# Pacing of the GpSimd embedding gathers: first-half gathers tied to PE front-end progress, later halves indexed by gather count

A Trainium2 kernel in raw Bass, reviewed for correctness before it was run.

## The reference

~~~python
import numpy as np
import jax
import jax.numpy as jnp
def _softmax(x, axis=-1):
    return jax.nn.softmax(x, axis=axis)
def _gelu(x):
    return jax.nn.gelu(x, approximate=True)
def _silu(x):
    return jax.nn.silu(x)
def _sigmoid(x):
    return jax.nn.sigmoid(x)
def _layernorm(x, axis=-1, eps=1e-05):
    m = jnp.mean(x, axis=axis, keepdims=True)
    v = jnp.var(x, axis=axis, keepdims=True)
    return (x - m) / jnp.sqrt(v + eps)
def _scatter_add(tgt, idx, src, axis=0):
    return tgt.at[idx].add(src)
def _segment_sum(src, seg, n):
    return jax.ops.segment_sum(src, seg, n)
kernel_name = 'mk_dlrm_tower_d1_rec_r8_2d8ee4'
def setup_inputs(seed: int=0):
    np.random.seed(seed)
    _w = jnp.asarray
    def _rec_inputs():
        import jax
        import jax.numpy as jnp
        _tk = jax.random.key(seed)
        dense_ctx = jax.random.normal(jax.random.fold_in(_tk, 190), (2048, 16), jnp.float32)
        ids = jnp.stack([jax.random.randint(jax.random.fold_in(_tk, 200 + f), (2048,), 0, v, jnp.int32) for f, v in enumerate([12500, 1250, 1250, 125000, 1000, 1250, 12500, 1000, 12500, 125000, 1000, 12500, 1250, 1000, 125000, 1000])], axis=1)
        tbl_0 = 0.05 * jax.random.normal(jax.random.fold_in(_tk, 500 + 0), (12500, 16), jnp.float32)
        tbl_1 = 0.05 * jax.random.normal(jax.random.fold_in(_tk, 500 + 1), (1250, 16), jnp.float32)
        tbl_2 = 0.05 * jax.random.normal(jax.random.fold_in(_tk, 500 + 2), (1250, 16), jnp.float32)
        tbl_3 = 0.05 * jax.random.normal(jax.random.fold_in(_tk, 500 + 3), (125000, 16), jnp.float32)
        tbl_4 = 0.05 * jax.random.normal(jax.random.fold_in(_tk, 500 + 4), (1000, 16), jnp.float32)
        tbl_5 = 0.05 * jax.random.normal(jax.random.fold_in(_tk, 500 + 5), (1250, 16), jnp.float32)
        tbl_6 = 0.05 * jax.random.normal(jax.random.fold_in(_tk, 500 + 6), (12500, 16), jnp.float32)
        tbl_7 = 0.05 * jax.random.normal(jax.random.fold_in(_tk, 500 + 7), (1000, 16), jnp.float32)
        tbl_8 = 0.05 * jax.random.normal(jax.random.fold_in(_tk, 500 + 8), (12500, 16), jnp.float32)
        tbl_9 = 0.05 * jax.random.normal(jax.random.fold_in(_tk, 500 + 9), (125000, 16), jnp.float32)
        tbl_10 = 0.05 * jax.random.normal(jax.random.fold_in(_tk, 500 + 10), (1000, 16), jnp.float32)
        tbl_11 = 0.05 * jax.random.normal(jax.random.fold_in(_tk, 500 + 11), (12500, 16), jnp.float32)
        tbl_12 = 0.05 * jax.random.normal(jax.random.fold_in(_tk, 500 + 12), (1250, 16), jnp.float32)
        tbl_13 = 0.05 * jax.random.normal(jax.random.fold_in(_tk, 500 + 13), (1000, 16), jnp.float32)
        tbl_14 = 0.05 * jax.random.normal(jax.random.fold_in(_tk, 500 + 14), (125000, 16), jnp.float32)
        tbl_15 = 0.05 * jax.random.normal(jax.random.fold_in(_tk, 500 + 15), (1000, 16), jnp.float32)
        _rk = jax.random.fold_in(_tk, 7)
        r_x0 = -0.000233584 + 0.999828 * jax.random.normal(jax.random.fold_in(_rk, 101), (2048, 39, 16), jnp.float32)
        W_top1 = 0.0606339 * jax.random.normal(jax.random.fold_in(_tk, 801), (272, 512), jnp.float32)
        W_top2 = 0.0441942 * jax.random.normal(jax.random.fold_in(_tk, 802), (512, 256), jnp.float32)
        W_top3 = 0.0625 * jax.random.normal(jax.random.fold_in(_tk, 803), (256, 1), jnp.float32)
        b_top1 = jnp.zeros((512,), jnp.float32)
        b_top2 = jnp.zeros((256,), jnp.float32)
        return (dense_ctx, ids, tbl_0, tbl_1, tbl_2, tbl_3, tbl_4, tbl_5, tbl_6, tbl_7, tbl_8, tbl_9, tbl_10, tbl_11, tbl_12, tbl_13, tbl_14, tbl_15, r_x0, W_top1, b_top1, W_top2, b_top2, W_top3)
    dense_ctx, ids, tbl_0, tbl_1, tbl_2, tbl_3, tbl_4, tbl_5, tbl_6, tbl_7, tbl_8, tbl_9, tbl_10, tbl_11, tbl_12, tbl_13, tbl_14, tbl_15, r_x0, W_top1, b_top1, W_top2, b_top2, W_top3 = _rec_inputs()
    def _L0_rec_setup():
        import jax, jax.numpy as jnp
        import numpy as np
        B, S, F, D, K = (1024, 16, 39, 16, 16)
        key = jax.random.key(seed)
        k1, k2, k3, k4, k5 = jax.random.split(key, 5)
        xl = jax.random.normal(k1, (B, S, D), dtype=jnp.float32)
        x0 = jax.random.normal(k2, (B, F, D), dtype=jnp.float32)
        w = jnp.broadcast_to(jnp.eye(D, dtype=jnp.float32), (K, D, D)) + 0.02 * jax.random.normal(k3, (K, D, D), dtype=jnp.float32)
        alpha = jnp.ones((S * F, K), dtype=jnp.float32) + 0.02 * jax.random.normal(k4, (S * F, K), dtype=jnp.float32)
        hv = jnp.ones((K, D, 1), dtype=jnp.float32) + 0.02 * jax.random.normal(k5, (K, D, 1), dtype=jnp.float32)
        return {'xl': xl, 'x0': x0, 'w': w, 'alpha': alpha, 'hv': hv}
    _L0_rec_all = _L0_rec_setup()
    _L0_rec_in = {k: v for k, v in _L0_rec_all.items() if k in ('w', 'alpha', 'hv')}
    del _L0_rec_all
    return {'dense_ctx': dense_ctx, 'ids': ids, 'tbl_0': tbl_0, 'tbl_1': tbl_1, 'tbl_2': tbl_2, 'tbl_3': tbl_3, 'tbl_4': tbl_4, 'tbl_5': tbl_5, 'tbl_6': tbl_6, 'tbl_7': tbl_7, 'tbl_8': tbl_8, 'tbl_9': tbl_9, 'tbl_10': tbl_10, 'tbl_11': tbl_11, 'tbl_12': tbl_12, 'tbl_13': tbl_13, 'tbl_14': tbl_14, 'tbl_15': tbl_15, 'r_x0': r_x0, 'W_top1': W_top1, 'b_top1': b_top1, 'W_top2': W_top2, 'b_top2': b_top2, 'W_top3': W_top3, 'L0_rec_w': _L0_rec_in['w'], 'L0_rec_alpha': _L0_rec_in['alpha'], 'L0_rec_hv': _L0_rec_in['hv']}
def reference(dense_ctx, ids, tbl_0, tbl_1, tbl_2, tbl_3, tbl_4, tbl_5, tbl_6, tbl_7, tbl_8, tbl_9, tbl_10, tbl_11, tbl_12, tbl_13, tbl_14, tbl_15, r_x0, W_top1, b_top1, W_top2, b_top2, W_top3, L0_rec_w, L0_rec_alpha, L0_rec_hv):
    import jax
    import jax.numpy as jnp
    def _L0_rec_ref(xl, x0, w, alpha, hv):
        import jax, jax.numpy as jnp
        import numpy as np
        B, S, F, D, K = (1024, 16, 39, 16, 16)
        b, s, d = xl.shape
        f = x0.shape[1]
        A = jnp.repeat(x0, s, axis=1)
        Bm = jnp.repeat(xl, f, axis=2).reshape(b, s * f, d)
        out = jnp.einsum('bnh,bnd,nk,khd,kd->bkh', A, Bm, alpha, w, hv[..., 0])
        return out
    e = jnp.stack([tbl_0[ids[:, 0]], tbl_1[ids[:, 1]], tbl_2[ids[:, 2]], tbl_3[ids[:, 3]], tbl_4[ids[:, 4]], tbl_5[ids[:, 5]], tbl_6[ids[:, 6]], tbl_7[ids[:, 7]], tbl_8[ids[:, 8]], tbl_9[ids[:, 9]], tbl_10[ids[:, 10]], tbl_11[ids[:, 11]], tbl_12[ids[:, 12]], tbl_13[ids[:, 13]], tbl_14[ids[:, 14]], tbl_15[ids[:, 15]]], axis=1)
    z = _L0_rec_ref(e, r_x0, L0_rec_w, L0_rec_alpha, L0_rec_hv)
    z = z.reshape(z.shape[0], -1)
    h = jnp.concatenate([z, dense_ctx], axis=1)
    h = jnp.maximum(h @ W_top1 + b_top1, 0.0)
    h = jnp.maximum(h @ W_top2 + b_top2, 0.0)
    y = h @ W_top3
    return y
_drawn_inputs = setup_inputs
def setup_inputs(seed=0):
    import zlib
    import numpy as np
    out = dict(_drawn_inputs(seed))
    spreads = {'b_top1': (0.0, 0.1), 'b_top2': (0.0, 0.1)}
    factors = {}
    for name, (base, spread) in spreads.items():
        noise = np.random.default_rng([zlib.crc32(name.encode()), seed]).standard_normal(out[name].shape)
        drawn = base * np.exp(spread * noise) if base else spread * noise
        out[name] = jnp.asarray(drawn.astype(out[name].dtype))
    for name, factor in factors.items():
        out[name] = (out[name] * factor).astype(out[name].dtype)
    return out
~~~

## The kernel before

This version passed the check below.

Parts that the change does not touch are left out, as marked.

~~~python
from contextlib import ExitStack
import concourse.bass as bass
from concourse import mybir
B, F, S, D, K = 2048, 39, 16, 16, 16
P = 128
HB = 256
NH = B // HB
CH = 2 * HB
NCH = B // CH
UNITS = 2 * ((F + 7) // 8)
BT = CH // P
NT = B // P
FT = (F + 7) // 8
HP = D // 2
QH = HP // 2
CW = 8
ZW = 2 * K
H1, H2 = 512, 256
VOCAB = [12500, 1250, 1250, 125000, 1000, 1250, 12500, 1000, 12500, 125000, 1000, 12500, 1250, 1000, 125000, 1000]
TP = 125
HOT = [4, 1, 2, 5, 12, 7, 10, 13, 15]
N_FIRST = 4
N_LAST = 7
KT = {f: VOCAB[f] // TP for f in HOT}
KT_AT = {f: sum(KT[g] for g in HOT[:n]) for n, f in enumerate(HOT)}
KT_ALL = sum(KT.values())
PACKS = [HOT[:N_FIRST], HOT[N_FIRST:]]
TABLE_LOADS = [[(0, 112), (112, TP)], [(0, TP)]]
PACK_K = [sum(KT[f] for f in pack) for pack in PACKS]
SIZES = [(0, 1, 8), (1, 5, 10), (5, 9, 8)]
assert all(KT[f] == size for lo, hi, size in SIZES for f in HOT[lo:hi])
SIZE_OF = {f: n for n, (lo, hi, _) in enumerate(SIZES) for f in HOT[lo:hi]}
SUMS = [[1, 2, 4, 5], [7, 10, 13, 12, 15]]
SUM_RUNS = [[(0, 2, 2, 3)], [(0, 3, 1, 3), (3, 2, 1, 3)]]
LAST_RUNS = [SUM_RUNS[0], [(0, 2, 1, 3), (3, 1, 1, 1)]]
SUM_W = 5 * D
def end_hot(n):
    return N_LAST if n == NH - 1 else len(HOT)
def hot_with(k, lo, hi):
    having = [j for j in range(lo, hi) if KT[HOT[j]] > k]
    assert having == list(range(having[0], having[-1] + 1))
    return having[0], having[-1] + 1
UH = FT
UNIT_OF = [0, 1, 4, 2, 3]
FILL_OF = [0, 0, 1, 2, 2]
FILL_STEPS = [[0, 1], [2], [3, 4]]
FILL_BLOCKS = [[0, 1], [4], [2, 3]]
X_TILES = 3
STEP_TILE = [0, 0, 1, 2, 2]
LAST_STEP = [1, 2, 4]
TILE_LOADS = [1, 2, 1]
TILE_ROWS = [32, 16, 32]
TILE_AT = [0, 64, 32]
X_ROWS = sum(TILE_ROWS)
NX = 5
NPROD = 4
NPLANE = 9
Y_TILES, QT = 4, 32
GATHERED = [[[f for f in fs if f not in HOT[:end_hot(n)]] for fs in ([0, 1, 2, 3, 4, 5, 6], [13, 14, 15], [7, 8, 9, 10, 11, 12])] for n in range(NH)]
FILL_PACK = [max([p for p, pack in enumerate(PACKS[:2]) for f in pack if f < top]) for top in (7, 16, 16)]
def _windows():
    found = []
    for ft in range(FT):
        fs = range(8 * ft, min(8 * ft + 8, F))
        found.append(next((base, inner) for base in range(S * D) for inner in range(4, 9)
                          if all(0 <= 256 * f // F - (base + 13 * (f % 8 // 2) + inner * (f % 2))
                                 and (256 * f + 255) // F - (base + 13 * (f % 8 // 2) + inner * (f % 2)) < CW
                                 for f in fs)))
    return found
WINDOWS = _windows()
def window_start(f):
    base, inner = WINDOWS[f // 8]
    return base + 13 * (f % 8 // 2) + inner * (f % 2)
EC = max(window_start(f) for f in range(8 * FT)) + CW
assert max(window_start(f) for f in range(16)) + CW <= 7 * D and min(window_start(f) for f in range(32, F)) >= 13 * D
AT_IDENT, AT_H_MASK, AT_K_MASK, AT_ROW = 0, P, 3 * P, 3 * P + K
N_CONSTS = AT_ROW + len(SIZES)
STEPS = UH * NH
BEFORE = -1
PLANES = {}
for _lo, _hi in [(0, N_FIRST), (N_FIRST, len(HOT))]:
    for _k in range(max(KT[f] for f in HOT[_lo:_hi])):
        PLANES.setdefault(BEFORE, []).append((0, *hot_with(_k, _lo, _hi), _k))
PLANES[0] = [PLANES[BEFORE].pop()]
KEEPS = {}
for _n in range(1, NH):
    _steps = range(1, 3) if _n == 1 else range(4, 7) if _n == 2 else range(7, 11) if _n == 3 else range(UH * (_n - 1) - 4, UH * (_n - 1) + 1)
    _most = max(KT.values())
    for _k in range(_most):
        PLANES.setdefault(_steps[_k * len(_steps) // _most], []).append((_n, *hot_with(_k, 0, end_hot(_n)), _k))
    KEEPS[_steps[-1] + (1 if _n == 1 else 2)] = _n
ALL_PLANES = [plane for s in sorted(PLANES) for plane in PLANES[s]]
PLANE_AT = {(n, lo, k): at for at, (n, lo, hi, k) in enumerate(ALL_PLANES)}
PLANES_BY = {n: max(at for at, plane in enumerate(ALL_PLANES) if plane[0] == n) + 1 for n in range(NH)}
FIRST_PLANES = sum(n == 0 and lo < N_FIRST for n, lo, hi, k in ALL_PLANES)
def kept_at(n, p):
    return p + 1 if n == 0 else n + 2
PE_IDS = 4
JOBS = {BEFORE: [("ids", n, j) for n in range(2) for j in range(0, len(HOT), 2)]}
for _n in range(2, PE_IDS):
    for _j in range(0, len(HOT), 2):
        JOBS.setdefault(2 * _n - 3 + _j // 5, []).append(("ids", _n, _j))
FIRST_JOBS = N_FIRST // 2
IDS_JOBS = (len(HOT) + 1) // 2
for _n in range(NH):
    for _t, _job in [(0, ("l1", _n, 0)), (1, ("l1", _n, 1)), (2, ("l2", _n, 0)), (4, ("l2", _n, 1)), (5, ("l3", _n, 0))]:
        JOBS.setdefault(min(UH * (_n + 1) + _t, STEPS), []).append(_job)
for _s in range(UH, STEPS + 1):
    JOBS.get(_s, []).sort(key=lambda job: job[1])
ALL_JOBS = [job for s in sorted(JOBS) for job in JOBS[s]]
JOB_AT = {job: n for n, job in enumerate(ALL_JOBS)}
def last_ids(n):
    return max(JOB_AT[job] for job in JOB_AT if job[:2] == ("ids", n))
IDLE_TURNS = {(0, 1): 4, (0, 2): 10, (1, 0): 10}
CONTRACTS = {2: [0, 1], 3: [2], 4: [3], 5: [4]}
for _n in range(1, NH):
    CONTRACTS[UH * _n + 3] = [UH * _n, UH * _n + 1, UH * _n + 2]
    CONTRACTS[UH * _n + 5] = [UH * _n + 3, UH * _n + 4]
GATHERS_AFTER = [-1, 1, 2]
IDS_REL = {UH * (n - 1) - 7: n for n in range(PE_IDS, NH)}
def x0_loads(tile):
    return sum(TILE_LOADS[was % X_TILES] for was in range(tile % NX, tile + 1, NX))
CB = 8
CW1, CX = H1 // CB, B // CB
def program(nc, t):
    fp32, bf16, fp16, i32 = mybir.dt.float32, mybir.dt.bfloat16, mybir.dt.float16, mybir.dt.int32
    ALU, ACT = mybir.AluOpType, mybir.ActivationFunctionType
    AX = mybir.AxisListType
    ctx = ExitStack()
    with ctx:
        def sb(name, shape, dt):
            return ctx.enter_context(nc.sbuf_tensor(name, shape, dt))
        def sem(name):
            return ctx.enter_context(nc.semaphore(name))
        banks = [ctx.enter_context(nc.psum_tensor(f"bank{n}", [P, 512], fp32)) for n in range(8)]
        win_bank, o_bank, z_bank, t_bank = banks[0:3], banks[3:5], banks[5], banks[6:8]
        consts = sb("consts", [P, N_CONSTS], fp32)
        ident = consts[:, AT_IDENT:AT_IDENT + P]
        h8_mask = consts[:, AT_H_MASK:AT_H_MASK + 2]
        h4_mask = sb("h4_mask", [P, 2], fp32)
        k_mask = consts[:, AT_K_MASK:AT_K_MASK + K]
        alpha = sb("alpha", [P, FT, K], fp32)
        row_of = sb("row_of", [P, len(SIZES)], fp32)
        id8 = sb("id8", [len(HOT), len(HOT)], fp32)
        alpha_r = sb("alpha_r", [P, 2, FT, K], fp32)
        alpha_p = sb("alpha_p", [P, FT, 3, 3 * K], bf16)
        w_hv = sb("w_hv", [P, 2, D + 1], fp32)
        v_dk = sb("v_dk", [P, 2, D], fp32)
        v_diag = sb("v_diag", [P, 2, 2 * P], fp32)
        m_w = sb("m_w", [P, UH, 2 * P], fp32)
        table = sb("table", [TP, KT_ALL, D], fp32)
        parts = sb("parts", [TP, KT_ALL, 3, D], bf16)
        ids_all = sb("ids_all", [P, NT, S], i32)
        ids_half = sb("ids_half", [len(HOT), B], fp16)
        pick = sb("pick", [len(HOT), len(HOT)], fp16)
        ids_b = sb("ids_b", [P, 2, len(HOT), HB], fp16)
        onehot = sb("onehot", [TP, NPLANE, len(HOT), HB], bf16)
        e = sb("e", [P, NT, EC], fp32)
        e_cols = sb("e_cols", [P, 2, 2, UH * P], fp32)
        x0 = sb("x0", [P, NX, HP * HB], fp32)
        warm = sb("warm", [P, 2], fp32)
        prod = sb("prod", [P, NPROD, HP * HB], fp32)
        spare = prod[:].rearrange("p a c -> p (a c)")
        n_win = FT * D // 2 * P // 2
        at_win = 2 * HP * HB
        windows_c = spare[:, at_win:at_win + n_win].bitcast(bf16).rearrange("p (g d c) -> p g d c", g=FT, d=D // 2)
        assert at_win + n_win <= NPROD * HP * HB
        first_rest = [prod[0:TP, 1, n * PACK_K[0] * D:(n + 1) * PACK_K[0] * D].rearrange("p (k d) -> p k d", d=D) for n in range(2)]
        zeros = sb("zeros", [P, 512], bf16)
        neg_ident = sb("neg_ident", [TP, TP], bf16)
        tower = sb("tower", [P, 10 * HB], fp32)
        h1 = tower[:, 0:4 * HB].rearrange("p (a c) -> p a c", a=H1 // P)
        h2 = tower[:, 4 * HB:6 * HB].rearrange("p (a c) -> p a c", a=H2 // P)
        z_t = tower[:, 6 * HB:10 * HB].rearrange("p (n a c) -> p n a c", n=2, a=2)
        ids_hot = tower[0:len(HOT), 0:B].bitcast(i32)
        ab_t = tower[:, 0:2 * FT * P].rearrange("p (s m) -> p s m", s=2)
        ctx_x = sb("ctx_x", [32 + D, B], fp32)
        ctx_w = sb("ctx_w", [32 + D, H1], fp32)
        w1_z = sb("w1_z", [P, 2, H1], fp32)
        w2 = sb("w2", [P, H1 // P, H2], fp32)
        b_w3 = sb("b_w3", [P, (H1 + 2 * H2) // P], fp32)
        b1, b2, w3 = b_w3[:, 0:H1 // P], b_w3[:, H1 // P:(H1 + H2) // P], b_w3[:, (H1 + H2) // P:]
        w3_col = sb("w3_col", [P, H2 // P, QT], fp32)
        y_rows = sb("y_rows", [P, 2, HB // Y_TILES], fp32)
# ... lines 185 to 218 left out
        zeros_set = sem("zeros_set")
        ab_summed = sem("ab_summed")
        alpha_cleared = sem("alpha_cleared")
        ab_t_kept = sem("ab_t_kept")
        m_summed = sem("m_summed")
        m_kept = sem("m_kept")
        hot_made = sem("hot_made")
        hot_used = sem("hot_used")
        rows_kept = sem("rows_kept")
        e_spread = sem("e_spread")
        win_turned = sem("win_turned")
        prod_made = sem("prod_made")
        z_summed = sem("z_summed")
        z_kept = sem("z_kept")
        t_filled = sem("t_filled")
        t_emptied = sem("t_emptied")
        N_TOWER_LOADS, N_CTX_LOADS = 2, 4
        block = ctx.enter_context(nc.Block())
        ab_bank = [win_bank[1], win_bank[1], win_bank[2], win_bank[2], win_bank[2]]
        M_SUMS = [([4], win_bank[1]), ([0, 1], z_bank), ([2, 3], win_bank[2])]
        ab_at, in_bank = [0, P, 0, P, 2 * P], [2, 2, 5, 5, 5]
        _first_k = KT[HOT[N_FIRST]]
        TABLES_LEFT = [(slice(KT_AT[HOT[N_FIRST]], KT_AT[HOT[N_FIRST]] + _first_k), o_bank[1][0:TP, 0:_first_k * D].rearrange("p (k d) -> p k d", d=D)),
# ... lines 242 to 246 left out
        def _(sp):
            def load_x0(tile):
                n, j = divmod(tile, X_TILES)
                row = n * X_ROWS + TILE_AT[j]
                if tile >= NX:
                    was_n, was_j = divmod(tile - NX, X_TILES)
                    sp.wait_ge(prod_made, was_n * UH + LAST_STEP[was_j] + 1)
                loads = TILE_LOADS[j]
                for i in range(loads):
                    sp.dma_start(x0[i:P:loads, tile % NX, :], t["x0"][row:row + TILE_ROWS[j], :].unsqueeze(1).to_broadcast(
                        [TILE_ROWS[j], P // (TILE_ROWS[j] * loads), HP * HB])).then_inc(in_x0[tile % NX], 16)
            def load_table(p):
                for f in PACKS[p]:
                    rows = t[f"tbl_{f}"].rearrange("(r k) d -> r (k d)", r=TP)
                    for lo, hi in TABLE_LOADS[p]:
                        sp.dma_start(table[lo:hi, KT_AT[f]:KT_AT[f] + KT[f], :].rearrange("r k d -> r (k d)"), rows[lo:hi, :]
                                     ).then_inc(in_table[p], 16)
            def load_ids(n):
                sp.wait_ge(hot_made, PLANES_BY[n - 2])
                sp.dma_start(ids_b[:, n % 2, :, :].rearrange("p f b -> p (f b)"), ids_rows[n].rearrange("f b -> (f b)").unsqueeze(0)
                             .to_broadcast([P, len(HOT) * HB])).then_inc(in_ids_b[n], 16)
            def load_ctx():
                rows = t["w1_ctx"].rearrange("(r a) c -> r a c", a=CB)
                for at in (0, 32):
                    sp.dma_start(ctx_x[at:at + D, :].rearrange("r (a c) -> r a c", a=CB), rows[:, :, CW1:]).then_inc(in_ctx, 16)
                    sp.dma_start(ctx_w[at:at + D, :].rearrange("r (a c) -> r a c", a=CB), rows[:, :, 0:CW1]).then_inc(in_ctx, 16)
            def store_y(n):
                sp.wait_ge(t_emptied, JOB_AT["l3", n, 0] + 1)
                sp.dma_start(t["out"][n].rearrange("(q b) -> q b", q=Y_TILES), y_rows[0:P:QT, n % 2, :]).then_inc(y_stored[n % 2], 16)
            ids = t["ids"].rearrange("(t p) f -> p t f", p=P)
            sp.dma_start(ids_all[:, 0:2, :], ids[:, 0:2, :]).then_inc(in_ids_0, 16)
            load_table(0)
            sp.dma_start(consts[:], t["consts"]).then_inc(in_consts, 16)
            sp.dma_start(w_hv[:], t["w_hv"].rearrange("(a p) h -> p a h", p=P)).then_inc(in_w_hv, 16)
            load_table(1)
            load_x0(0)
            sp.dma_start(ids_all[:, 2:, :], ids[:, 2:, :]).then_inc(in_ids, 16)
            sp.dma_start(h4_mask[:], t["consts"][0:P:2, AT_H_MASK:AT_H_MASK + 2].unsqueeze(0).to_broadcast([2, P // 2, 2])).then_inc(in_h4, 16)
            sp.wait_ge(gathered[0][0], 16 * 2 * len(GATHERED[0][0]))
            load_x0(1)
            sp.wait_ge(gathered[0][1], 16 * 2 * len(GATHERED[0][1]))
            load_x0(2)
            sp.wait_ge(gathered[0][2], 16 * 2 * len(GATHERED[0][2]))
            sp.dma_start(b_w3[:], t["b_w3"]).then_inc(in_b_w3, 16)
            load_x0(3)
            sp.wait_ge(prod_made, 2)
            load_ctx()
            sp.dma_start(w1_z[:], t["w1_z"].rearrange("(a p) n -> p a n", p=P)).then_inc(in_tower, 16)
            sp.wait_ge(prod_made, 4)
            load_x0(4)
            sp.dma_start(w2[:], t["w2"].rearrange("(a p) n -> p a n", p=P)).then_inc(in_tower, 16)
            sp.wait_ge(ids_cast, 2)
            sp.dma_start(ids_rows.rearrange("n f b -> f n b"), ids_half[:].rearrange("f (n b) -> f n b", b=HB)).then_inc(ids_stored, 16)
            sp.wait_ge(ids_stored, 16)
            for tile in range(NX, X_TILES * NH):
                if tile % X_TILES == 0 and PE_IDS - 1 <= tile // X_TILES < NH - 1:
                    load_ids(tile // X_TILES + 1)
                load_x0(tile)
                if tile >= 4 * X_TILES and tile % X_TILES == 0:
                    store_y(tile // X_TILES - 4)
            for n in range(NH - 4, NH):
                store_y(n)
            for n in range(2):
                sp.wait_ge(y_stored[n], 16 * NH // 2)
        @block.gpsimd
        def _(pool):
            pool.wait_ge(in_ids_0, 16)
            for n in range(NH):
                if n == 1:
                    pool.wait_ge(in_ids, 16)
                for j in range(3):
                    if UH * (n - 1) + GATHERS_AFTER[j] > 0:
                        pool.wait_ge(prod_made, UH * (n - 1) + GATHERS_AFTER[j])
                    for f in GATHERED[n][j]:
                        for tile in range(2 * n, 2 * n + 2):
                            nc.gpsimd.indirect_dma_start(
                                out=e[:, tile, f * D:(f + 1) * D], out_offset=None, in_=t[f"tbl_{f}"][:, :],
                                in_offset=bass.IndirectOffsetOnAxis(ap=ids_all[:, tile, f:f + 1], axis=0)
                            ).then_inc(gathered[n][j], 16)
        @block.vector
        def _(dve):
            def make_plane(n, lo, hi, k):
                if k == 0 and n == 0 and lo == 0:
                    dve.wait_ge(t_emptied, FIRST_JOBS)
                elif k == 0 and n < PE_IDS:
                    dve.wait_ge(t_emptied, last_ids(n) + 1)
                elif k == 0:
                    dve.wait_ge(ids_rel, n - PE_IDS + 1)
                at = PLANE_AT[n, lo, k]
                if at >= NPLANE:
                    dve.wait_ge(hot_used, at - NPLANE + 1)
                nc.vector.tensor_scalar(onehot[:, at % NPLANE, lo:hi, :], ids_b[0:TP, n % 2, lo:hi, :],
                                        float(k), None, ALU.is_equal).then_inc(hot_made, 1)
            def keep_rows(n, packs):
                dve.wait_ge(hot_used, FIRST_PLANES if (n, packs) == (0, [0]) else PLANES_BY[n])
                for p in packs:
                    for first, places, fields, apart in (SUM_RUNS if n < NH - 1 else LAST_RUNS)[p]:
                        src = bass.AP(o_bank[p], first * D, [[512, P], [3 * SUM_W, 2], [fields * D, places], [1, fields * D], [SUM_W, 3]])
                        dst = bass.AP(e, 2 * n * EC + SUMS[p][first] * D, [[NT * EC, P], [EC, 2], [apart * D, places], [1, fields * D]])
                        made = nc.vector.tensor_reduce(dst, src, AX.X, ALU.add)
                made.then_inc(rows_kept, 1)
            def split_off(n):
                ks = slice(0, PACK_K[0])
                dve.wait_ge(table_split, n + 1)
                nc.vector.tensor_tensor(first_rest[n], table[:, ks, :] if n == 0 else first_rest[0], parts[:, ks, n, :],
                                        ALU.subtract).then_inc(first_left, 1)
            nc.vector.memset(zeros[:], 0.0).then_inc(zeros_set, 1)
            nc.vector.memset(warm[:], 0.0).then_inc(warm_set, 1)
            nc.vector.memset(e[:, :, S * D:], 0.0).then_inc(padded, 1)
            nc.vector.memset(w3_col[:], 0.0).then_inc(w3_cleared, 1)
            nc.vector.memset(alpha_p[:], 0.0).then_inc(alpha_cleared, 1)
            dve.wait_ge(in_id8, 16)
            nc.vector.tensor_copy(pick[:], id8[:]).then_inc(pick_made, 1)
            dve.wait_ge(in_ids_hot, 16)
            nc.vector.tensor_scalar(ids_half[:, 0:HB], ids_hot[:, 0:HB], 2048.0, None, ALU.min).then_inc(ids_cast, 1)
            nc.vector.tensor_scalar(ids_half[:, HB:], ids_hot[:, HB:], 2048.0, None, ALU.min).then_inc(ids_cast, 1)
            dve.wait_ge(in_alpha, 16)
            dve.wait_ge(alpha_cleared, 1)
            for n in range(3):
                src = alpha[:] if n == 0 else alpha_r[:, n - 1, :, :]
                if n > 0:
                    dve.wait_ge(alpha_rest, n)
                nc.vector.tensor_copy(alpha_p[:, :, n, K:2 * K], src).then_inc(alpha_split, 1)
                if n < 2:
                    dve.wait_ge(alpha_split, n + 1)
                    nc.vector.tensor_tensor(alpha_r[:, n, :, :], src, alpha_p[:, :, n, K:2 * K], ALU.subtract).then_inc(alpha_rest, 1)
            for n, plane in enumerate(PLANES[BEFORE][:FIRST_PLANES]):
                make_plane(*plane)
                if n in (1, 3):
                    split_off(n // 2)
                elif n == 4:
                    dve.wait_ge(in_consts, 16)
                    nc.vector.tensor_scalar(neg_ident[:], ident[0:TP, 0:TP], -1.0, None, ALU.mult).then_inc(neg_made, 1)
            dve.wait_ge(v_made, 1)
            for a in range(2):
                made = nc.vector.tensor_tensor(
                    v_diag[:, a, :].rearrange("p (g k h) -> p g k h", g=HP, k=K),
                    v_dk[:, a, :].rearrange("p (g h) -> p g h", g=HP).unsqueeze(2).to_broadcast([P, HP, K, 2]),
                    k_mask.unsqueeze(1).unsqueeze(3).to_broadcast([P, HP, K, 2]), ALU.mult)
            made.then_inc(v_spread, 1)
            for n, plane in enumerate(PLANES[BEFORE][FIRST_PLANES:]):
                if n == 2:
                    keep_rows(0, [0])
                make_plane(*plane)
            def multiply(s):
                n, g = divmod(s, UH)
                tile = n * X_TILES + STEP_TILE[g]
                j = FILL_OF[g]
                dve.wait_ge(in_x0[tile % NX], 16 * x0_loads(tile))
                dve.wait_ge(win_turned, fill_at(n, j) + 1)
                if s >= NPROD:
                    dve.wait_ge(z_summed, s - NPROD + 1)
                elif s == 1:
                    dve.wait_ge(table_split, 3)
                elif s > 1:
                    dve.wait_ge(ab_summed, FT - 3 + s)
                at = FILL_STEPS[j].index(g) * HB
                nc.vector.tensor_tensor(
                    prod[:, s % NPROD, :].rearrange("p (q b) -> p q b", q=HP), x0[:, tile % NX, :].rearrange("p (q b) -> p q b", q=HP),
                    win_bank[j][:, at:at + HB].unsqueeze(1).to_broadcast([P, HP, HB]), ALU.mult).then_inc(prod_made, 1)
            for s in range(STEPS):
                multiply(s)
# ... lines 409 to 419 left out
        def _(act):
            def empty(job):
# ... lines 422 to 424 left out
                if kind == "ids":
                    if n >= 2 and m == 0:
                        act.wait_ge(hot_made, PLANES_BY[n - 2])
                    hi = min(m + 2, len(HOT))
                    for row, (first, end, _) in enumerate(SIZES):
                        cols = range(max(m, first), min(hi, end))
                        if len(cols) > 0:
                            made = nc.scalar.activation(ids_b[0:TP, n % 2, cols[0]:cols[-1] + 1, :].rearrange("p f b -> p (f b)"),
                                                        src[0:TP, (cols[0] - m) * HB:(cols[-1] + 1 - m) * HB],
                                                        ACT.Identity, bias=row_of[0:TP, row:row + 1])
                elif kind == "l1":
                    for i in range(2):
                        block = m + 2 * i
                        made = nc.scalar.activation(h1[:, block, :], src[:, i * HB:(i + 1) * HB], ACT.Relu, bias=b1[:, block:block + 1])
                elif kind == "l2":
                    made = nc.scalar.activation(h2[:, m, :], src[:, 0:HB], ACT.Relu, bias=b2[:, m:m + 1])
                else:
# ... lines 442 to 445 left out
            def spread_e(n, j):
# ... lines 447 to 449 left out
                if n >= 2:
                    act.wait_ge(win_turned, fill_at(n - 2, j) + 1)
                if n == 0 and j == 1:
                    act.wait_ge(padded, 1)
                for ft in FILL_BLOCKS[j]:
                    base, inner = WINDOWS[ft]
                    for lo in range(2):
                        src = bass.AP(e, 2 * n * EC + base + inner * lo, [[NT * EC, P], [EC, 2], [13, 4], [0, 2], [1, CW]])
                        dst = bass.AP(e_cols, n % 2 * 2 * UH * P + ft * P + 2 * CW * lo,
                                      [[4 * UH * P, P], [UH * P, 2], [4 * CW, 4], [CW, 2], [1, CW]])
                        made = nc.scalar.copy(dst, src)
                made.then_inc(e_spread, 1)
# ... lines 462 to 468 left out
            def keep_ab(ft):
                act.wait_ge(ab_summed, in_bank[ft])
                if ft == 0:
                    act.wait_ge(ids_cast, 2)
# ... lines 473 to 486 left out
            def keep_z(n):
                act.wait_ge(z_summed, UH * (n + 1))
                nc.scalar.copy(z_t[:, n % 2, :, :].rearrange("p a c -> p (a c)"), z_bank[:]).then_inc(z_kept, 1)
            def cut_m(n, mask):
# ... lines 491 to 517 left out
            keep_part(0, 2)
            for ft in range(FT):
                keep_ab(ft)
            keep_part(1, 0)
# ... lines 522 to 534 left out
            for s in range(STEPS):
                n, g = divmod(s, UH)
                jobs = JOBS.get(s, [])
                if g == 0 and n > 1:
                    empty(jobs[0])
                    jobs = jobs[1:]
                if g == 0 and n > 0:
                    keep_z(n - 1)
                if g in (0, 1):
                    spread_e(n, g + 1)
                elif g == 3 and n + 1 < NH:
                    spread_e(n + 1, 0)
                if s == UH:
                    act.wait_ge(in_b_w3, 16)
                for job in jobs:
# ... lines 550 to 557 left out
        def _(pe):
            def fill_t(job):
                kind, n, m = job
                at = JOB_AT[job]
                out = t_bank[at % 2]
                if at >= 2:
                    pe.wait_ge(t_emptied, at if kind == "l1" and m == 0 else at - 1)
                if kind == "ids":
                    pe.wait_ge(ids_cast, 1 if n == 0 else 2)
                    for f in range(m, min(m + 2, len(HOT))):
                        made = nc.tensor.matmul(out[0:TP, (f - m) * HB:(f - m + 1) * HB], pick[:, f:f + 1].to_broadcast([len(HOT), TP]),
                                                ids_half[:, n * HB:(n + 1) * HB], start=True, stop=True)
                elif kind == "l1":
                    if m == 0:
                        for block in range(H1 // P):
                            rows = slice(32 * (block % 2), 32 * (block % 2) + D)
                            nc.tensor.matmul(t_bank[(at + block) % 2][:, block // 2 * HB:(block // 2 + 1) * HB],
                                             ctx_w[rows, block * P:(block + 1) * P], ctx_x[rows, n * HB:(n + 1) * HB],
                                             start=block < 2, stop=False, skip_group_check=True)
                        pe.wait_ge(z_kept, n + 1)
                    for i in range(2):
                        w = slice((m + 2 * i) * P, (m + 2 * i + 1) * P)
                        for a in range(2):
                            made = nc.tensor.matmul(out[:, i * HB:(i + 1) * HB], w1_z[:, a, w], z_t[:, n % 2, a, :],
                                                    start=False, stop=a == 1, skip_group_check=True)
                elif kind == "l2":
                    for k in (0, 2, 1, 3):
                        if m == 0:
# ... lines 586 to 597 left out
            def pick_rows(n, lo, hi, k):
                pe.wait_ge(hot_made, PLANE_AT[n, lo, k] + 1)
                if k == 0 and n > 0:
                    pe.wait_ge(rows_kept, kept_at(n - 1, 1))
                for j in range(lo, hi):
                    f = HOT[j]
                    p = 0 if f in SUMS[0] else 1
                    at = SUMS[p].index(f)
                    for bt in range(2):
                        out = o_bank[p][:, bt * 3 * SUM_W:(bt + 1) * 3 * SUM_W].rearrange("p (s f d) -> p s f d", s=3, d=D)[:, :, at, :]
                        made = nc.tensor.matmul(out, onehot[:, PLANE_AT[n, lo, k] % NPLANE, j, bt * P:(bt + 1) * P],
                                                parts[:, KT_AT[f] + k, :, :],
                                                start=k == 0 and bt == 0 and f == next(g for g in HOT[lo:hi] if g in SUMS[p]), stop=k == KT[f] - 1, skip_group_check=True)
                made.then_inc(hot_used, 1)
            def rest_sums(n):
                if n == 0:
# ... lines 614 to 621 left out
            def turn_windows(n, j):
                if n == 0 and j > 0:
                    pe.wait_ge(m_kept, 1 if j == 1 else 3)
                if n > 0:
                    pe.wait_ge(prod_made, UH * (n - 1) + FILL_STEPS[j][-1] + 1)
                for _ in range(IDLE_TURNS.get((n, j), 0)):
                    nc.tensor.transpose(win_bank[j][:, 0:P], ident, ident)
                pe.wait_ge(e_spread, fill_at(n, j) + 1)
                at = FILL_BLOCKS[j][0] * P
                for i in range(len(FILL_STEPS[j])):
                    for bt in range(2):
                        if len(FILL_STEPS[j]) == 2:
                            src = e_cols[:, n % 2, bt, at + i:at + 2 * P:2]
                        else:
                            src = e_cols[:, n % 2, bt, at:at + P]
                        made = nc.tensor.transpose(win_bank[j][:, i * HB + bt * P:i * HB + (bt + 1) * P], src, ident)
                made.then_inc(win_turned, 1)
            def contract(s):
                n, g = divmod(s, UH)
                if g == 0 and n > 0:
                    pe.wait_ge(z_kept, n)
                if n == 0 and g in (0, 3):
                    pe.wait_ge(m_kept, 2 if g == 0 else 3)
                pe.wait_ge(prod_made, s + 1)
                for hp in range(HP):
                    a, q = divmod(hp, QH)
                    made = nc.tensor.matmul(z_bank[q * ZW:(q + 1) * ZW, a * HB:(a + 1) * HB], m_w[:, UNIT_OF[g], hp * ZW:(hp + 1) * ZW],
                                            prod[:, s % NPROD, hp * HB:(hp + 1) * HB], start=g == 0 and a == 0, stop=g == UH - 1,
                                            skip_group_check=True)
                made.then_inc(z_summed, 1)
            def sum_ab(ft):
                for part in range(3):
                    for odd in range(2):
                        for q in range(QH):
                            made = nc.tensor.matmul(
                                ab_bank[ft][q * 2 * K:(q + 1) * 2 * K, ab_at[ft]:ab_at[ft] + P],
                                alpha_p[:, ft, part, (1 - odd) * K:(3 - odd) * K], windows_c[:, ft, 2 * q + odd, :],
                                start=part == 0 and odd == 0 and ab_at[ft] == 0, stop=part == 2 and odd == 1, skip_group_check=True)
                made.then_inc(ab_summed, 1)
            def sum_m(n):
                units, bank = M_SUMS[n]
# ... lines 663 to 680 left out
            pe.wait_ge(in_win[1], 16)
            for ft in range(2, FT):
                sum_ab(ft)
            pe.wait_ge(table_split, 3)
            for plane in PLANES[BEFORE][:FIRST_PLANES]:
                pick_rows(*plane)
            pe.wait_ge(in_consts, 16)
            rest_sums(0)
            pe.wait_ge(v_spread, 1)
            pe.wait_ge(ab_t_kept, FT)
            sum_m(0)
            turn_windows(0, 0)
            rest_sums(1)
            fill_t(JOBS[BEFORE][IDS_JOBS])
            pe.wait_ge(table_split, 6)
            for plane in PLANES[BEFORE][FIRST_PLANES:]:
                pick_rows(*plane)
            sum_m(1)
# ... lines 699 to 705 left out
            for s in range(STEPS):
                n, g = divmod(s, UH)
                if s == 2:
                    for unit in CONTRACTS[2]:
# ... lines 710 to 715 left out
                if s == 1 or g == 2:
                    turn_windows(n, g)
                elif g == 4 and n + 1 < NH:
                    turn_windows(n + 1, 0)
                planes = PLANES.get(s - 1, []) if s > 2 else []
                units = CONTRACTS.get(s, []) if s not in (0, 2, 4) else []
                if s == UH * (NH - 1):
                    contract(units[0])
                    units = units[1:]
# ... lines 725 to 729 left out
                if g in (1, 3):
                    for plane in planes:
                        pick_rows(*plane)
                if s == UH:
                    pe.wait_ge(in_ctx, 16 * N_CTX_LOADS)
                    pe.wait_ge(in_tower, 16 * N_TOWER_LOADS)
                for job in JOBS.get(s, []):
                    if job[0] != "l3":
                        fill_t(job)
                if g == 0 and n > 0:
                    turn_windows(n, 1)
                if g not in (1, 3):
# ... lines 742 to 748 left out
def _constants():
    import numpy as np
    part = np.arange(P)
    windows_c = np.zeros((P, FT, D // 2, 2, 8, CW), np.uint16)
    for f in range(F):
        for g in range(256):
# ... lines 755 to 758 left out
    first_row = -part[:, None] * np.array([size for _, _, size in SIZES], np.float32)
    return {"windows_c": windows_c.reshape(P, FT, D // 2, P),
            "consts": np.concatenate([np.eye(P, dtype=np.float32), h_mask, k_mask, first_row], axis=1, dtype=np.float32)}
def kernel(**inputs):
# ... lines 763 to 766 left out
    w1 = a["W_top1"]
    x0 = np.concatenate([a["r_x0"], np.zeros((B, 8 * FT - F, D), np.float32)], axis=1)
    x0 = x0.reshape(2 * NCH, HB, FT, 8, HP, 2).transpose(0, 2, 3, 5, 4, 1)
    arrays = _constants()
    arrays.update({f"tbl_{f}": a[f"tbl_{f}"] for f in range(S)})
    arrays.update({
        "ids": a["ids"], "ids_t": a["ids"].T[HOT + [f for f in range(S) if f not in HOT]],
        "x0": x0.reshape(NCH * UNITS * 2 * CW, HP * HB),
        "alpha": np.concatenate([a["L0_rec_alpha"], np.zeros((P * FT - S * F, K), np.float32)]),
        "w_hv": np.concatenate([a["L0_rec_w"].transpose(2, 0, 1), a["L0_rec_hv"].transpose(1, 0, 2)], axis=2)
                .reshape(D // 2, 2, K, D + 1).transpose(1, 0, 2, 3).reshape(D * K, D + 1),
# ... lines 778 to 784 left out
    t = {name.removesuffix("_dram"): nc.dram_tensor(name, value.shape, mybir.dt.from_np(value.dtype), kind="ExternalInput").ap()
         for name, value in arrays.items()}
    t["ids_half"] = nc.dram_tensor("ids_half_dram", (S, B), mybir.dt.float16).ap()
    t["w1_ctx_parts"] = nc.dram_tensor("w1_ctx_parts_dram", (3, D, CB, CW1 + CX), mybir.dt.bfloat16).ap()
    out = nc.dram_tensor("out_dram", (B, 1), mybir.dt.float32, kind="ExternalOutput").ap()
# ... lines 790 to 793 left out
~~~

## The change

The indirect gathers of the first half are no longer all issued at once. From the seventh on, each waits for PE to pass a point of the setup work: two window sums, all window sums, then successive one-hot planes. This keeps the early DMA bandwidth for the tables, constants and windows that the critical path needs first. Later halves keep their pacing against `prod_made`, now keyed by the running gather index `at` instead of by the group `j`.

~~~diff
--- before.py
+++ after.py
@@ -92,8 +92,11 @@
 ALL_PLANES = [plane for s in sorted(PLANES) for plane in PLANES[s]]
 PLANE_AT = {(n, lo, k): at for at, (n, lo, hi, k) in enumerate(ALL_PLANES)}
 PLANES_BY = {n: max(at for at, plane in enumerate(ALL_PLANES) if plane[0] == n) + 1 for n in range(NH)}
 FIRST_PLANES = sum(n == 0 and lo < N_FIRST for n, lo, hi, k in ALL_PLANES)
+OLD_AFTER = {0: -1, 6: 1, 8: 2}
+FRONT_AB = {6: 2, 8: FT}
+FRONT_HOT = {9: 3, 10: 6, 11: FIRST_PLANES, 12: FIRST_PLANES + 3, 13: FIRST_PLANES + 6}
 def kept_at(n, p):
     return p + 1 if n == 0 else n + 2
 PE_IDS = 4
 JOBS = {BEFORE: [("ids", n, j) for n in range(2) for j in range(0, len(HOT), 2)]}
@@ -115,9 +118,8 @@
 CONTRACTS = {2: [0, 1], 3: [2], 4: [3], 5: [4]}
 for _n in range(1, NH):
     CONTRACTS[UH * _n + 3] = [UH * _n, UH * _n + 1, UH * _n + 2]
     CONTRACTS[UH * _n + 5] = [UH * _n + 3, UH * _n + 4]
-GATHERS_AFTER = [-1, 1, 2]
 IDS_REL = {UH * (n - 1) - 7: n for n in range(PE_IDS, NH)}
 def x0_loads(tile):
     return sum(TILE_LOADS[was % X_TILES] for was in range(tile % NX, tile + 1, NX))
 CB = 8
@@ -313,17 +315,23 @@
             pool.wait_ge(in_ids_0, 16)
             for n in range(NH):
                 if n == 1:
                     pool.wait_ge(in_ids, 16)
+                at = 0
                 for j in range(3):
-                    if UH * (n - 1) + GATHERS_AFTER[j] > 0:
-                        pool.wait_ge(prod_made, UH * (n - 1) + GATHERS_AFTER[j])
                     for f in GATHERED[n][j]:
                         for tile in range(2 * n, 2 * n + 2):
+                            if n == 0 and at in FRONT_AB:
+                                pool.wait_ge(ab_summed, FRONT_AB[at])
+                            elif n == 0 and at in FRONT_HOT:
+                                pool.wait_ge(hot_used, FRONT_HOT[at])
+                            elif n > 0 and at in OLD_AFTER and UH * (n - 1) + OLD_AFTER[at] > 0:
+                                pool.wait_ge(prod_made, UH * (n - 1) + OLD_AFTER[at])
                             nc.gpsimd.indirect_dma_start(
                                 out=e[:, tile, f * D:(f + 1) * D], out_offset=None, in_=t[f"tbl_{f}"][:, :],
                                 in_offset=bass.IndirectOffsetOnAxis(ap=ids_all[:, tile, f:f + 1], axis=0)
                             ).then_inc(gathered[n][j], 16)
+                            at += 1
         @block.vector
         def _(dve):
             def make_plane(n, lo, hi, k):
                 if k == 0 and n == 0 and lo == 0:
~~~

## The check

The check is the build for the chip, then a run in the instruction-level simulator with its race detector on. The run must end, and the outputs must be finite and agree with the reference within bounds. The ways it can end:

A. it passes
B. a data race: two accesses to the same memory (SBUF, PSUM or DRAM) that nothing orders, a PSUM bank conflict among them
C. a semaphore race: a wait that different increments can meet, or an increment or clear that is not ordered with a wait and can change what the wait sees
D. deadlock or hang: instructions wait on each other for ever, whether the build finds the cycle, the simulator stops, or the run times out
E. NaN or inf turns up in an output or on the way
F. wrong values: finite, but they differ from the reference by more than the check allows
G. a read of memory that was never written or still holds another tile's data, or an access out of bounds
H. the build refuses the kernel: no space, an operand or instruction that the hardware rules do not allow, or a check of the builder such as low-precision accumulation
I. the chip stops the program with an error

## The review, before the run

**Deadlock through the new Pool waits (highest risk).** For n=0 the gathered fields are [0,3,6], [14] and [8,9,11], which is 6+2+6 = 14 DMAs with `at` running 0..13. `at` 0..5 wait for nothing new. `at` 6 waits `ab_summed` 2 and `at` 8 waits 5. `at` 9..13 wait `hot_used` 3, 6, 10, 13 and 16.

The thresholds are reachable:
- `sum_ab` increments once per `ft`, so `ab_summed` ends at FT = 5.
- The first pack gives 10 planes (k<10), so `FIRST_PLANES` is 10.
- The second pack also gives 10 planes. One is popped to `PLANES[0]`, so 19 planes stand in `PLANES[BEFORE]`, which PE runs before its step loop, and 16 is reached there.

A cycle would need PE's first 16 planes to depend on `gathered[0][1]` or `gathered[0][2]`.
- **PE:** before the second batch it runs `turn_windows(0, 0)`, which needs `spread_e(0, 0)`. That uses the fields of blocks 0 and 1, so group `gathered[0][0]` and pack 0 rows. Group 0 is `at` 0..5 and is not gated.
- **DVE:** planes 10..18 are made before `multiply(0)`. They wait at most `hot_used` 10 through `at - NPLANE + 1`, plus `t_emptied`. `keep_rows(0, [0])` waits `hot_used` 10. None needs a gather.
- **ACT:** `spread_e(0, 1)` and `spread_e(0, 2)` are in the step loop. Fill 1 reads field 13, a pack 1 row, so it must already follow `keep_rows(0, [1])`, which waits `PLANES_BY[0]` = 20. The passing version therefore already reached `hot_used` 20 without ACT getting past that point, and the added gather dependence cannot close a loop through it.
- **SP:** tables 0 and 1, `consts`, `w_hv`, `h4_mask` and x0 tile 0 are issued before the first `gathered` wait. Behind the later waits stand x0 tiles 2 and 3, `b_w3`, and the ctx and tower weights. None feeds the first 16 planes.
- `alpha`, `id8`, `ids_hot` and the windows are not on the SP queue shown. Their issue lies in omitted lines, which is the residual uncertainty.

**Last half, n=7.** `end_hot` is 7, so fields 13 and 15 are gathered and group 1 has 6 DMAs (`at` 6..11). The fixed key 8 now falls inside group 1, where the old third wait stood before group 2 (`at` 12). The wait for `prod_made` 32 therefore comes four gathers earlier, and Pool's program order still puts it before all of group 2. It is stricter, not weaker. `prod_made` 32 counts n≤6 products and does not depend on n=7 gathers.

**Halves 1..6.** Group sizes are 6, 2, 6, so keys 0, 6, 8 equal the old group starts. The `> 0` guard gives the same skips: n=1 has none at 0, then waits of 1 and 2.

**Memory ordering.** `e` has a slot per tile (`[P, NT, EC]`), so gathers never reuse a slot. The waits are pacing only. The memset covers columns from `S * D`, and `keep_rows` writes only hot fields, with `LAST_RUNS` leaving 13 and 15 to the gathers. No write is doubled.

**Index reads.** n=0 reads tiles 0 and 1 after `in_ids_0`. n=1 still waits `in_ids`. Unchanged.

**Semaphores.** `ab_summed` and `hot_used` are incremented only by PE, by 1, in program order, so each threshold names one instruction. Pool is one more reader. `gathered[n][j]` still receives 16 per DMA with the same DMA count, and SP waits for the full 96, 32 and 96. `at` advances once per DMA and resets per n.

**Build, shapes, numerics.** `FT` and `FIRST_PLANES` are defined before use. `GATHERS_AFTER` has no other use in the code shown. Gather operands are untouched, so values cannot change.

**Least trusted place.** The `FRONT_HOT` waits up to `FIRST_PLANES + 6`, because they make Pool depend on PE while SP and ACT depend on Pool. The trace above finds no back edge.

A 95%, B 1%, C 1%, D 2%, E 0%, F 0%, G 0%, H 1%, I 0%.

Forecast: A.

## The result

The version passed the check. It also gave the right result on a Trainium2 chip.

## Which parts matter

Each of these was run through the same check:

- the change without its part at lines 119 to 119 (from `GATHERS_AFTER = [-1, 1, 2]`) of the kernel before: passed the check

## Why

**What the change can do to correctness.** Each gather's destination, index column and `.then_inc(gathered[n][j], 16)` are unchanged. `e` has a separate slot per tile (`[P, NT, EC]`), so a delayed gather overwrites nothing. In half 0, where new waits are added, and in the last half, where one moves earlier, the main way to fail is a wait that never ends.

**The first half.** `GATHERED[0]` is [0,3,6], [14], [8,9,11], so `at` runs 0..13 with groups of 6, 2 and 6 DMAs. `FRONT_AB = {6: 2, 8: FT}` asks for at most 5, and `sum_ab` increments once per `ft`. `FRONT_HOT` asks for 3, 6, 10, 13 and 16. `FIRST_PLANES` is 10, and 19 planes stand in `PLANES[BEFORE]`, so PE reaches 16 before its step loop.

**Why no cycle closes.** In PE's code `turn_windows(0, 0)` stands after the first ten `pick_rows` and before the second batch. It waits for `e_spread`. `FILL_BLOCKS[0]` covers blocks 0 and 1, and the assert `<= 7 * D` keeps their windows within fields 0..6. `FILL_PACK[0]` works out to 0. So of the embedding rows it needs only those of `gathered[0][0]` and pack 0. Group 0 is `at` 0..5, which no key of `FRONT_AB` or `FRONT_HOT` names.

On DVE, planes 10..18 wait at most `hot_used` 10, since 18 - 9 + 1 = 10, and `keep_rows(0, [0])` waits for `FIRST_PLANES`, also 10. PE supplies ten planes without any gather. On SP, both tables, `consts`, `w_hv`, `h4_mask` and x0 tile 0 are issued before the first `sp.wait_ge(gathered[0][0], ...)`. The x0 tiles, `b_w3` and tower weights behind those waits do not feed the first 16 planes.

**A slip that would break it (not run).** Suppose `FRONT_HOT` had key 5 with value `FIRST_PLANES + 3`. Pool's sixth gather, the last of group 0, would wait for 13 planes. In PE's code `turn_windows(0, 0)` comes before plane 11. PE would wait there for ACT's `spread_e(0, 0)`, which needs that gather, and Pool would wait for PE. The same would follow from a threshold that PE reaches only after first-half windows 2, or, at a key up to 7, only after first-half windows 1.

**Later halves.** For n = 1..6 the groups are again 6, 2 and 6, so keys 0, 6 and 8 of `OLD_AFTER` fall on the old group starts, with the same `> 0` guard. For n = 7 fields 13 and 15 join group 1, which becomes 6 DMAs at `at` 6..11. Key 8 then falls inside that group, and the wait for `prod_made` 32 comes four gathers earlier than before. Product 32 is step 31, in half 6. ACT's first `spread_e(7, 0)` stands at step 33, so product 32 needs no gather of half 7.

**Disjoint columns.** `keep_rows` writes only the hot fields. `LAST_RUNS` reaches 7, 10 and 12 in pack 1 and leaves 13 and 15 to the gathers, which agrees with `end_hot`.

**Semaphores.** In the printed code only PE increments `ab_summed` and `hot_used`, by 1 and in program order, so each threshold names one instruction.

**What the evidence does not settle.** The run that kept `GATHERS_AFTER` passed too, and the full change without it passed, so the removed constant is inert. No run isolates any single threshold. The loads of `alpha`, `id8`, `ids_hot` and the windows, and the waits at the head of `spread_e`, are in lines left out; that they hold back nothing is inferred from the pass. Whether the pacing saves time is not shown.

## On a chip

This version also gave the right result on a Trainium2 chip, so the pass was borne out there. Speed stays open: the Trainium skill's page "DMA: Bandwidth & Descriptors" says that DMAs from all issuing engines interleave on the same 16 DMA engines, which makes relief for early loads plausible, but no timing is shown. In the printed code the change moves gather timing and leaves each gather's operands as they were, and every `e` slot is written for one half only; that the readers wait for `gathered` rests on the left-out head of `spread_e` and on the passing run.

## The review in hindsight

The forecast of A was right. The step that decided it was to ask whether PE's first 16 planes need `gathered[0][1]` or `gathered[0][2]`, and to follow PE, DVE, ACT and SP separately. Seeing that `turn_windows(0, 0)` stands before the second batch and draws, of the gathers, only on the ungated group 0 ruled out the likeliest cycle.

It also recounted n = 7, found that key 8 no longer falls on a group start, and argued that the displaced wait is stricter and still reachable.

One link was stated more than worked out: DVE's `t_emptied` waits were dismissed with "None needs a gather". The count for the second pack is `last_ids(0) + 1` = 5, and ACT's code before the step loop that supplies it is partly left out above, so full proof was not available. The remark that `GATHERS_AFTER` has no other use was limited to the code shown; the passing run settles it.

## What to carry to other kernels

When waits are added only to pace DMAs, list what the awaited engine needs, directly or through other engines, before it reaches each threshold, and check that no gated DMA, nor anything queued behind it, is on that list. When a wait moves from a group index to a running count, recount the group sizes on every trip, the odd last one included. In this kernel key 8 moved into the middle of a group for n = 7 and was harmless because the wait became earlier and was still reachable.
